# Three-layer field-interaction network on gathered embeddings with a three-layer top MLP

A Trainium2 kernel in raw Bass, and a series of changes to it. Each change is traced through the code, then its result is given.

The GpSimd engine gathers 24 embedding rows per sample for four tiles of 128 samples, and each row is split into three bf16 parts that the tensor engine transposes into PSUM, from where they are copied into `x0t`. Work then runs over eight pairs, each with two halves of 32 samples: selection matmuls replicate rows into `ring`, the vector engine multiplies them into `z1a`, `z1b` and `z2`, and matmuls reduce these into `x1_ps` and `x2_ps`. Between the first two layers the scalar engine copies x1 out of PSUM into `x1q`, and the sync engine spreads it by DMA over the 128 partitions of `bx`, which has one slot per pair parity. A third interaction layer works through `x2t`, `bd` and `g_sb`, and the top MLP finishes in `ring`, `x1_ps`, `x2_ps` and `ps6`. Counting semaphores such as `z_ready`, `x1_done`, `b_copied` and `b_ready` order every hand-over and every reuse of a buffer.

## The inputs

The reference program's inputs, by name, type and shape:

~~~text
dense_ctx: float32 [512, 16]
ids: int32 [512, 24]
tbl_0: float32 [1000, 16]
tbl_1: float32 [1000, 16]
tbl_2: float32 [1000, 16]
tbl_3: float32 [1000, 16]
tbl_4: float32 [125000, 16]
tbl_5: float32 [1250, 16]
tbl_6: float32 [1000, 16]
tbl_7: float32 [1000, 16]
tbl_8: float32 [1250, 16]
tbl_9: float32 [1250, 16]
tbl_10: float32 [1000, 16]
tbl_11: float32 [12500, 16]
tbl_12: float32 [12500, 16]
tbl_13: float32 [125000, 16]
tbl_14: float32 [1000, 16]
tbl_15: float32 [1000, 16]
tbl_16: float32 [12500, 16]
tbl_17: float32 [12500, 16]
tbl_18: float32 [1000, 16]
tbl_19: float32 [1000, 16]
tbl_20: float32 [125000, 16]
tbl_21: float32 [12500, 16]
tbl_22: float32 [1250, 16]
tbl_23: float32 [125000, 16]
W_top1: float32 [208, 512]
b_top1: float32 [512]
W_top2: float32 [512, 256]
b_top2: float32 [256]
W_top3: float32 [256, 1]
L0_rec_W0: float32 [576, 64]
L0_rec_W1: float32 [1536, 64]
L0_rec_W2: float32 [1536, 64]
~~~

## The kernel

This version passes the check below.

~~~python
from contextlib import ExitStack
import numpy as np
import concourse.bass as bass
from concourse import mybir
B, F, D = 512, 24, 16
H = 64
PARTS = 3
XR = PARTS * F
TILES = B // 128
PAIRS = 2 * TILES
HB = 32
N = HB * D
LAST = TILES - 1
KD = F // 2 + 1
KC = 5
C1 = -(-KD // KC)
U2 = 8
V2 = 16
I2, J2 = F // U2, H // V2
QH = H // 32
GB = 8
GP = HB // GB
GC = (F + 1) * GB
M1, M2 = 512, 256
Q1, Q2 = M1 // 128, M2 // 128
WARM = 40
def dlrm_tower(nc, ids, tables, dense_t, w0a, w0b, w1, w2, wt1, bt1, wt2, bt2, wt3,
               sel_a1, sel_b1, sel_x0, sel_n, eye_f, eye_b, mask, out):
    f32, bf16, i32 = mybir.dt.float32, mybir.dt.bfloat16, mybir.dt.int32
    ALU, ACT, AX = mybir.AluOpType, mybir.ActivationFunctionType, mybir.AxisListType
    L1_OPS, OPS = 3, 3 + 2 * I2
    SLOTS = [(0, 1), (2, 3), (0, 1), (2,), (3,), (0,), (1,), (2,), (3,)]
    def ops(p, idx):
        if isinstance(p, int) and p == -1:
            return idx + 1
        n = p * OPS + (idx + L1_OPS + 1)
        return n - L1_OPS if isinstance(p, int) and p == PAIRS - 1 else n
    def slot_free(p, idx):
        first, last = isinstance(p, int) and p <= 0, isinstance(p, int) and p == PAIRS - 1
        if idx in (0, 1):
            if first:
                return None if p == -1 else ops(-1, 2)
            return ops(p - 1, (6, 8)[idx])
        if idx == 2:
            return ops(p, 0)
        if idx in (3, 4):
            return ops(p - 1, 8) if last else ops(p, 1)
        if idx in (5, 6):
            return ops(p - 1, 6) if last else ops(p, 2)
        return ops(p, idx - 4)
    AUX6 = ["T1", "X0n_e", "X2T_e", "G1_e", "X0n_o", "X2T_o", "G1_o"]
    AUX7 = ["T0", "A1_e0", "A1_e1", "G0_e", "A1_o0", "A1_o1", "G0_o"]
    PRE6, PRE7 = 3, 3
    B_COPIES = 16 * 3
    def aux6(t, name):
        order = [x for x in AUX6 if x[0] != "T"] if isinstance(t, int) else AUX6
        return t * len(AUX6) + (PRE6 + order.index(name) + 1)
    def aux7(t, name):
        order = [x for x in AUX7 if x[0] == "G"] if isinstance(t, int) else AUX7
        return t * len(AUX7) + (PRE7 + order.index(name) + 1)
    with ExitStack() as ctx:
        def sb(name, shape, dt=f32):
            return ctx.enter_context(nc.sbuf_tensor(name, shape, dt))
        def psum(name, shape):
            return ctx.enter_context(nc.psum_tensor(name, shape, f32))
        def sem(name):
            return ctx.enter_context(nc.semaphore(name))
        ids_sb = sb("ids_sb", [128, TILES, F], i32)
        w0a_sb = sb("w0a_sb", [128, C1, H])
        w0b_sb = sb("w0b_sb", [128, C1, H])
        w0_sb = sb("w0_sb", [128, C1, H])
        w1_sb = sb("w1_sb", [128, I2, J2, H])
        w2_sb = sb("w2_sb", [128, F, H])
        wt1a_sb = sb("wt1a_sb", [128, M1])
        wt1b_sb = sb("wt1b_sb", [H + D, M1])
        wt2_sb = sb("wt2_sb", [128, Q1, M2])
        wt3_sb = sb("wt3_sb", [128, Q2])
        bt1_sb = sb("bt1_sb", [128, Q1])
        bt2_sb = sb("bt2_sb", [128, Q2])
        sel_a1_sb = sb("sel_a1_sb", [XR, 128], bf16)
        sel_b1_sb = sb("sel_b1_sb", [XR, C1, 128], bf16)
        sel_x0_sb = sb("sel_x0_sb", [XR, I2, 128], bf16)
        sel_n_sb = sb("sel_n_sb", [XR, F], bf16)
        eye_f_sb = sb("eye_f_sb", [128, 128])
        eye_b_sb = sb("eye_b_sb", [128, 128], bf16)
        mask_sb = sb("mask_sb", [128, GB])
        emb = sb("emb", [128, TILES, F, D])
        rest = sb("rest", [128, D, F])
        parts = sb("parts", [128, D, PARTS, F], bf16)
        x0t = sb("x0t", [XR, PAIRS * 2 * N], bf16)
        a1 = sb("a1", [128, 2, 2, N])
        z1a = sb("z1a", [128, 2, 2, N])
        z1b = sb("z1b", [128, 2, N])
        x1q = sb("x1q", [32, 2, QH, N])
        bx = sb("bx", [128, 2, 2, J2, N])
        z2 = sb("z2", [128, I2, 2, J2, N])
        x2_sb = sb("x2_sb", [128, N])
        x2t = sb("x2t", [128, GP, 128])
        bd = sb("bd", [128, 2 * GP, F + 1, GB])
        g_sb = sb("g_sb", [128, F + 1, PAIRS, HB])
        s1 = sb("s1", [128, PAIRS, HB])
        in_a = sb("in_a", [128, PAIRS, 2, HB])
        in_b = sb("in_b", [H + D, PAIRS, 2, HB])
        h1 = z2[:, 0, 0]
        h2 = z2[:, 0, 1, 0:Q2]
        y_sb = sb("y_sb", [1, B])
        ring = psum("ring", [128, 4, N])
        x1_ps = psum("x1_ps", [128, N])
        x2_ps = psum("x2_ps", [128, N])
        ps6 = psum("ps6", [128, N])
        ps7 = psum("ps7", [128, N])
        ids_in = sem("ids_in")
        consts_in = sem("consts_in")
        w0_in = sem("w0_in")
        w_in = sem("w_in")
        gathers_issued = sem("gathers_issued")
        rows_landed = sem("rows_landed")
        split_step = sem("split_step")
        parts_ready = sem("parts_ready")
        w0_ready = sem("w0_ready")
        reps_ready = sem("reps_ready")
        z_ready = sem("z_ready")
        x1_done = sem("x1_done")
        l2_done = sem("l2_done")
        s1_ready = sem("s1_ready")
        b_copied = sem("b_copied")
        b_quadrant = sem("b_quadrant")
        b_ready = sem("b_ready")
        aux6_full, aux6_free = sem("aux6_full"), sem("aux6_free")
        aux7_full, aux7_free = sem("aux7_full"), sem("aux7_free")
        x0t_ready = sem("x0t_ready")
        x0t_half = sem("x0t_half")
        a1_ready = sem("a1_ready")
        bd_ready = sem("bd_ready")
        sum_cols = sem("sum_cols")
        x2_copied = sem("x2_copied")
        x2t_ready = sem("x2t_ready")
        g_ready = sem("g_ready")
        z3_done = sem("z3_done")
        in_ready_v, in_ready_a = sem("in_ready_v"), sem("in_ready_a")
        z3_ready = sem("z3_ready")
        h1_done = sem("h1_done")
        h1_ready_v, h1_ready_a = sem("h1_ready_v"), sem("h1_ready_a")
        h2_done = sem("h2_done")
        h2_ready_v, h2_ready_a = sem("h2_ready_v"), sem("h2_ready_a")
        y_done, y_ready, y_out = sem("y_done"), sem("y_ready"), sem("y_out")
        block = ctx.enter_context(nc.Block())
        def split(builder, engine, e, t):
            hi, mid, lo = (parts[:, :, k, :] for k in range(PARTS))
            builder.tensor_copy(hi, e).then_inc(split_step, 1)
            engine.wait_ge(split_step, 3 * t + 1)
            builder.tensor_tensor(rest[:], e, hi, ALU.subtract).then_inc(split_step, 1)
            engine.wait_ge(split_step, 3 * t + 2)
            builder.tensor_copy(mid, rest[:]).then_inc(split_step, 1)
            engine.wait_ge(split_step, 3 * t + 3)
            builder.tensor_tensor(lo, rest[:], mid, ALU.subtract).then_inc(parts_ready, 1)
        def x0t_pieces(t, part, bank):
            at = x0t[:, t * 4 * N:(t + 1) * 4 * N] if isinstance(t, int) else x0t[:, bass.ds(t * (4 * N), 4 * N)]
            dst = at.rearrange("r (q d b) -> r q d b", q=4, b=HB)[:, :, 8 * part:8 * part + 8]
            src = bank[:].bitcast(bf16)[0:XR, :].rearrange("r (d q b) -> r q d b", q=4, b=HB)
            return [(dst[:, q], src[:, q]) for q in range(4)]
        @block.sync
        def _(sp):
            sp.dma_start(ids_sb[:], ids).then_inc(ids_in, 16)
            for dst, src in ((eye_b_sb, eye_b), (sel_a1_sb, sel_a1), (sel_b1_sb, sel_b1), (sel_x0_sb, sel_x0)):
                sp.dma_start(dst[:], src).then_inc(consts_in, 16)
            for dst, src in ((w0a_sb, w0a), (w0b_sb, w0b)):
                sp.dma_start(dst[:], src).then_inc(w0_in, 16)
            for dst, src in ((w1_sb[:], w1), (sel_n_sb[:], sel_n), (mask_sb[:], mask), (eye_f_sb[:], eye_f),
                             (w2_sb[0:H], w2), (w2_sb[H:2 * H], w2),
                             (wt1a_sb[:], wt1[0:128]), (wt1b_sb[:], wt1[128:2 * H + H + D]),
                             (wt2_sb[:], wt2), (wt3_sb[:], wt3), (bt1_sb[:], bt1), (bt2_sb[:], bt2),
                             (in_b[H:H + D].rearrange("p a s b -> p (a s b)"), dense_t)):
                sp.dma_start(dst, src).then_inc(w_in, 16)
            for p in range(PAIRS):
                if p:
                    sp.wait_ge(b_ready, B_COPIES * p)
                if p >= 2:
                    sp.wait_ge(z_ready, ops(p - 2, OPS - 1))
                sp.wait_ge(b_copied, p + 1)
                for half in range(2):
                    for u in range(2):
                        sp.dma_start(bx[u * V2:(u + 1) * V2, p % 2, :, half::2], x1q[half * V2:(half + 1) * V2])\
                            .then_inc(b_quadrant, 16)
                sp.wait_ge(b_quadrant, 64 * (p + 1))
                for q in range(1, 4):
                    sp.dma_start(bx[32 * q:32 * (q + 1), p % 2], bx[0:32, p % 2]).then_inc(b_ready, 16)
            sp.wait_ge(y_ready, 1)
            sp.dma_start(out, y_sb[:]).then_inc(y_out, 16)
            sp.wait_ge(y_out, 16)
        @block.gpsimd
        def _(pool):
            pool.wait_ge(ids_in, 16)
            for t in range(TILES):
                for f in range(F):
                    nc.gpsimd.indirect_dma_start(
                        out=emb[:, t, f, :], out_offset=None, in_=tables[f][:, :],
                        in_offset=bass.IndirectOffsetOnAxis(ap=ids_sb[:, t, f:f + 1], axis=0),
                    ).then_inc(rows_landed, 16)
                    if (t, f) == (0, F - 4):
                        pool.sem_inc(gathers_issued, 1)
                pool.wait_ge(rows_landed, 16 * F * (t + 1))
                if t:
                    pool.wait_ge(x0t_ready, 2 * t)
                    split(nc.gpsimd, pool, emb[:, t].rearrange("p f d -> p d f"), t)
        @block.vector
        def _(dve):
            def layer1(p, idx, q):
                if idx == 0:
                    if not (isinstance(p, int) and p == -1):
                        dve.wait_ge(x1_done, p + 1)
                    dve.wait_ge(a1_ready, p * 2 + 4)
                dve.wait_ge(reps_ready, ops(p, idx))
                b = SLOTS[idx][0]
                if idx < 2:
                    left = a1[:, q, idx].rearrange("p (a n) -> p a n", a=1).to_broadcast([128, 2, N])
                    nc.vector.tensor_tensor(z1a[:, idx], ring[:, b:b + 2], left, ALU.mult).then_inc(z_ready, 1)
                else:
                    nc.vector.tensor_tensor(z1b[:], ring[:, b:b + 2], a1[:, q], ALU.mult).then_inc(z_ready, 1)
            def layer2(p, i, s, q):
                if i == 0 and s == 0:
                    dve.wait_ge(b_ready, p * B_COPIES + B_COPIES)
                if s == 0 and not (isinstance(p, int) and p == 0):
                    dve.wait_ge(l2_done, p * I2 + (i + 1 - I2))
                idx = L1_OPS + 2 * i + s
                dve.wait_ge(reps_ready, ops(p, idx))
                b = SLOTS[idx][0]
                x0 = ring[:, b:b + 1].to_broadcast([128, J2, N])
                nc.vector.tensor_tensor(z2[:, i, s], x0, bx[:, q, s], ALU.mult).then_inc(z_ready, 1)
            def sum_x1(p):
                dve.wait_ge(b_copied, p + 1)
                at = s1[:, p] if isinstance(p, int) else s1[:, bass.ds(p, 1)].rearrange("p a b -> p (a b)")
                nc.vector.reduce_sum(at, x1_ps[:].rearrange("p (d b) -> p b d", b=HB), AX.X).then_inc(s1_ready, 1)
            def period(p, q, last=False):
                if not last:
                    for idx in range(L1_OPS):
                        layer1(p, idx, 1 - q)
                for i in range(I2):
                    for s in range(2):
                        layer2(p, i, s, q)
                    if i == 0 and not last:
                        sum_x1(p + 1)
            dve.wait_ge(w_in, 16 * 13)
            for q in range(2 * GP):
                last_col = nc.vector.tensor_copy(bd[:, q, F, :], mask_sb[:])
            last_col.then_inc(sum_cols, 1)
            dve.wait_ge(w0_in, 32)
            nc.vector.tensor_tensor(w0_sb[:], w0a_sb[:], w0b_sb[:], ALU.add).then_inc(w0_ready, 1)
            dve.wait_ge(rows_landed, 16 * F)
            split(nc.vector, dve, emb[:, 0].rearrange("p f d -> p d f"), 0)
            dve.wait_ge(aux6_full, 1)
            for dst, src in x0t_pieces(0, 1, ps6):
                cp = nc.vector.tensor_copy(dst, src)
            cp.then_inc(x0t_half, 1)
            dve.wait_ge(x0t_half, 1)
            dve.sem_inc(aux6_free, 1)
            dve.sem_inc(x0t_ready, 1)
            def a1_copy(q):
                dve.wait_ge(aux6_full, 2 + q)
                nc.vector.tensor_copy(a1[:, q, 1], ps6[:]).then_inc(aux6_free, 1)
                dve.wait_ge(aux6_free, 2 + q)
                dve.sem_inc(a1_ready, 1)
            a1_copy(0)
            for idx in range(L1_OPS):
                layer1(-1, idx, 0)
            a1_copy(1)
            sum_x1(0)
            period(0, 0)
            with dve.Fori(0, LAST) as t:
                period(t * 2 + 1, 1)
                period(t * 2 + 2, 0)
            period(PAIRS - 1, 1, last=True)
            for s in range(2):
                nc.vector.tensor_copy(in_a[0:H, :, s, :], s1[s * H:(s + 1) * H])
            dve.wait_ge(g_ready, 2 * PAIRS)
            for s in range(2):
                cp = nc.vector.tensor_copy(in_a[H:2 * H, :, s, :], g_sb[s * H:(s + 1) * H, F])
            cp.then_inc(in_ready_v, 1)
            for s, bank in enumerate((x1_ps, x2_ps)):
                dve.wait_ge(in_ready_a, s + 1)
                z3 = in_b[0:H, :, s, :]
                nc.vector.tensor_tensor(z3, bank[H:2 * H, 0:PAIRS * HB].rearrange("p (a b) -> p a b", b=HB), z3,
                                        ALU.add).then_inc(z3_ready, 1)
            for q in range(1, Q1, 2):
                dve.wait_ge(h1_done, q + 1)
                nc.vector.tensor_scalar(h1[:, q], ring[:, q], bt1_sb[:, q:q + 1], 0.0,
                                        ALU.add, ALU.max).then_inc(h1_ready_v, 1)
            dve.wait_ge(h2_done, 2)
            nc.vector.tensor_scalar(h2[:, 1], x2_ps[:], bt2_sb[:, 1:2], 0.0, ALU.add, ALU.max)\
                .then_inc(h2_ready_v, 1)
            dve.wait_ge(y_done, 1)
            nc.vector.tensor_copy(y_sb[:], ps6[0:1, :]).then_inc(y_ready, 1)
        @block.tensor
        def _(pe):
            def cols(p, s):
                return x0t[:, p * (2 * N) + s * N:p * (2 * N) + (s + 1) * N] if isinstance(p, int) else \
                    x0t[:, bass.ds(p * (2 * N) + s * N, N)]
            def select(dst, sel, p, s):
                return nc.tensor.matmul(dst, sel, cols(p, s), start=True, stop=True)
            def reps(p, idx):
                free = slot_free(p, idx)
                if free is not None:
                    pe.wait_ge(z_ready, free)
                if idx < 2:
                    todo = [(sel_b1_sb[:, c], idx) for c in range(2)]
                elif idx == 2:
                    todo = [(sel_b1_sb[:, 2], s) for s in range(2)]
                else:
                    i, s = divmod(idx - L1_OPS, 2)
                    todo = [(sel_x0_sb[:, i], s)]
                for b, (sel, s) in zip(SLOTS[idx], todo):
                    mm = select(ring[:, b], sel, p + 1 if idx < L1_OPS else p, s)
                mm.then_inc(reps_ready, 1)
            def halves(acc, w, z, first, final):
                for s in range(2):
                    mm = nc.tensor.matmul(acc[s * H:(s + 1) * H, :], w, z(s), start=first, stop=final)
                return mm
            def main1(p, c):
                if c == 0:
                    pe.wait_ge(z_ready, ops(p, 1))
                    if not (isinstance(p, int) and p == -1):
                        pe.wait_ge(s1_ready, p + 1)
                if c == 2:
                    pe.wait_ge(z_ready, ops(p, 2))
                mm = halves(x1_ps, w0_sb[:, c], lambda s: z1b[:, s] if c == 2 else z1a[:, s, c], c == 0, c == 2)
                if c == 2:
                    mm.then_inc(x1_done, 1)
            def main2(p, i, j):
                if j == 0:
                    pe.wait_ge(z_ready, ops(p, L1_OPS + 2 * i + 1))
                    if i == 0 and not (isinstance(p, int) and p == 0):
                        pe.wait_ge(x2_copied, p * 1)
                mm = halves(x2_ps, w1_sb[:, i, j], lambda s: z2[:, i, s, j],
                            (i, j) == (0, 0), (i, j) == (I2 - 1, J2 - 1))
                if j == J2 - 1:
                    mm.then_inc(l2_done, 1)
            def transposes(tiles, part, count):
                bank, free = ((ps7, aux7_free), (ps6, aux6_free))[part]
                pe.wait_ge(parts_ready, tiles)
                if not (isinstance(count, int) and count == 1):
                    pe.wait_ge(free, count - 1)
                for d in range(8):
                    tp = nc.tensor.transpose(bank[:].bitcast(bf16)[0:XR, d * 128:(d + 1) * 128],
                                             parts[:, 8 * part + d].rearrange("p a f -> p (a f)"), eye_b_sb[:])
                tp.then_inc((aux7_full, aux6_full)[part], 1)
            def left_factor(p, s, count, parts_in, bank=7):
                bank, full, free = (ps7, aux7_full, aux7_free) if bank == 7 else (ps6, aux6_full, aux6_free)
                pe.wait_ge(x0t_ready, parts_in)
                pe.wait_ge(free, count - 1)
                select(bank[:], sel_a1_sb[:], p, s).then_inc(full, 1)
            def x0_by_column(p, count):
                pe.wait_ge(aux6_free, count - 1)
                for s in range(2):
                    for g in range(GP):
                        by_group = x0t[:].rearrange("r (m g) -> r g m", g=GP)[:, g]
                        at = p * (2 * 128) + s * 128
                        c = by_group[:, at:at + 128] if isinstance(p, int) else by_group[:, bass.ds(at, 128)]
                        q = s * GP + g
                        mm = nc.tensor.matmul(ps6[:, q * F:(q + 1) * F], c, sel_n_sb[:], start=True, stop=True)
                mm.then_inc(aux6_full, 1)
            def x2_by_column(p, count):
                pe.wait_ge(x2_copied, p + 1)
                pe.wait_ge(aux6_free, count - 1)
                for g in range(GP):
                    c = x2_sb[:].rearrange("r (m g) -> r g m", g=GP)[:, g]
                    tp = nc.tensor.transpose(ps6[:, g * 128:(g + 1) * 128], c, eye_f_sb[:])
                tp.then_inc(aux6_full, 1)
            def outer_sums(p, count6, count7):
                pe.wait_ge(x2t_ready, p + 1)
                pe.wait_ge(bd_ready, p + 1)
                for g in range(GP):
                    if g == 0:
                        pe.wait_ge(aux7_free, count7 - 1)
                    if g == 2:
                        pe.wait_ge(aux6_free, count6 - 1)
                    bank = (ps7, ps6)[g // 2]
                    at = (g % 2) * GC
                    for s in range(2):
                        mm = nc.tensor.matmul(bank[s * H:(s + 1) * H, at:at + GC], x2t[:, g, s * H:(s + 1) * H],
                                              bd[:, s * GP + g].rearrange("p f b -> p (f b)"),
                                              start=True, stop=True)
                    if g == 1:
                        mm.then_inc(aux7_full, 1)
                    if g == 3:
                        mm.then_inc(aux6_full, 1)
            def early(p, t, x, last=False):
                if not last:
                    reps(p, 1)
                main2(p - 1, 1, 2)
                if not last:
                    reps(p, 2)
                main2(p - 1, 1, 3)
                reps(p, 3)
                reps(p, 4)
                if not last:
                    main1(p, 0)
                reps(p, 5)
                reps(p, 6)
                if not last:
                    main1(p, 1)
                    main1(p, 2)
                main2(p - 1, 2, 0)
                main2(p - 1, 2, 1)
                reps(p, 7)
                main2(p - 1, 2, 2)
                main2(p - 1, 2, 3)
                reps(p, 8)
                x2_by_column(p - 1, aux6(t, "X2T_" + x))
                main2(p, 0, 0)
                outer_sums(p - 1, aux6(t, "G1_" + x), aux7(t, "G0_" + x))
            def late(p, t, x, last=False):
                main2(p, 0, 1)
                if x == "e" and not last:
                    transposes(t + 2, 0, aux7(t, "T0"))
                    transposes(t + 2, 1, aux6(t, "T1"))
                main2(p, 0, 2)
                main2(p, 0, 3)
                if not last:
                    left_factor(p + 2, 0, aux7(t, "A1_%s0" % x), t * 2 + 4)
                    reps(p + 1, 0)
                main2(p, 1, 0)
                if not last:
                    left_factor(p + 2, 1, aux7(t, "A1_%s1" % x), t * 2 + 4)
                x0_by_column(p, aux6(t, "X0n_" + x))
                main2(p, 1, 1)
            pe.wait_ge(consts_in, 16 * 4)
            pe.wait_ge(gathers_issued, 1)
            for _ in range(WARM):
                nc.tensor.matmul(x2_ps[:, 0:128], eye_b_sb[:], eye_b_sb[:], start=True, stop=True)
            transposes(1, 0, 1)
            transposes(1, 1, 1)
            left_factor(0, 0, 2, 2)
            left_factor(0, 1, 2, 2, bank=6)
            for idx in range(L1_OPS):
                reps(-1, idx)
            pe.wait_ge(w0_ready, 1)
            for c in range(C1):
                main1(-1, c)
            left_factor(1, 0, 3, 2)
            left_factor(1, 1, 3, 2, bank=6)
            for idx in range(5):
                reps(0, idx)
            main1(0, 0)
            reps(0, 5)
            reps(0, 6)
            main1(0, 1)
            main1(0, 2)
            reps(0, 7)
            reps(0, 8)
            pe.wait_ge(w_in, 16 * 13)
            main2(0, 0, 0)
            with pe.Fori(0, LAST) as t:
                late(t * 2, t, "e")
                early(t * 2 + 1, t, "e")
                late(t * 2 + 1, t, "o")
                early(t * 2 + 2, t, "o")
            p = PAIRS - 1
            late(p - 1, LAST, "e", last=True)
            early(p, LAST, "e", last=True)
            late(p, LAST, "o", last=True)
            main2(p, 1, 2)
            main2(p, 1, 3)
            for j in range(J2):
                main2(p, 2, j)
            x2_by_column(p, aux6(LAST, "X2T_o"))
            outer_sums(p, aux6(LAST, "G1_o"), aux7(LAST, "G0_o"))
            pe.wait_ge(g_ready, 2 * PAIRS)
            for f in range(0, F, 2):
                for odd in range(2):
                    for s, bank in enumerate((x1_ps, x2_ps)):
                        mm = nc.tensor.matmul(bank[odd * H:(odd + 1) * H, 0:PAIRS * HB],
                                              w2_sb[s * H:(s + 1) * H, f + odd],
                                              g_sb[s * H:(s + 1) * H, f + odd].rearrange("p a b -> p (a b)"),
                                              start=(f == 0), stop=(f == F - 2))
            mm.then_inc(z3_done, 1)
            pe.wait_ge(in_ready_v, 1)
            for q in range(Q1):
                nc.tensor.matmul(ring[:, q], wt1a_sb[:, q * 128:(q + 1) * 128],
                                 in_a[:].rearrange("p a s b -> p (a s b)"), start=True, stop=False)
            pe.wait_ge(z3_ready, 2)
            for q in range(Q1):
                nc.tensor.matmul(ring[:, q], wt1b_sb[:, q * 128:(q + 1) * 128],
                                 in_b[:].rearrange("p a s b -> p (a s b)"), start=False, stop=True)\
                    .then_inc(h1_done, 1)
            for m, bank in enumerate((x1_ps, x2_ps)):
                for q in range(Q1):
                    if m == 0:
                        pe.wait_ge((h1_ready_a, h1_ready_v)[q % 2], q // 2 + 1)
                    mm = nc.tensor.matmul(bank[:], wt2_sb[:, q, m * 128:(m + 1) * 128], h1[:, q],
                                          start=(q == 0), stop=(q == Q1 - 1))
                mm.then_inc(h2_done, 1)
            for m in range(Q2):
                pe.wait_ge((h2_ready_a, h2_ready_v)[m], 1)
                mm = nc.tensor.matmul(ps6[0:1, :], wt3_sb[:, m:m + 1], h2[:, m], start=(m == 0), stop=(m == Q2 - 1))
            mm.then_inc(y_done, 1)
        @block.scalar
        def _(act):
            def copy(dst, src):
                return nc.scalar.activation(dst, src, ACT.Copy)
            def x0t_copy(t, part, count):
                bank, full, free = ((ps7, aux7_full, aux7_free), (ps6, aux6_full, aux6_free))[part]
                act.wait_ge(full, count)
                for dst, src in x0t_pieces(t, part, bank):
                    cp = copy(dst, src)
                cp.then_inc(free, 1)
                act.wait_ge(free, count)
                act.sem_inc(x0t_ready, 1)
            def a1_copy(parity, s, count):
                act.wait_ge(aux7_full, count)
                copy(a1[:, parity, s], ps7[:]).then_inc(aux7_free, 1)
                act.wait_ge(aux7_free, count)
                act.sem_inc(a1_ready, 1)
            def b_copy(p):
                act.wait_ge(x1_done, p + 1)
                if not (isinstance(p, int) and p == 0):
                    act.wait_ge(b_ready, p * B_COPIES)
                for s in range(2):
                    for h in range(QH):
                        at = s * H + h * 32
                        cp = copy(x1q[:, s, h], x1_ps[at:at + 32, :])
                cp.then_inc(b_copied, 1)
            def bd_build(t, p, name):
                act.wait_ge(aux6_full, aux6(t, name))
                for b in range(GB):
                    cp = nc.scalar.activation(bd[:, :, 0:F, b], ps6[:, 0:2 * GP * F].rearrange("p (q f) -> p q f", f=F),
                                              ACT.Copy, scale=mask_sb[:, b:b + 1])
                cp.then_inc(aux6_free, 1)
                act.wait_ge(aux6_free, aux6(t, name))
                act.sem_inc(bd_ready, 1)
            def x2_copy(p):
                act.wait_ge(l2_done, p * I2 + I2)
                copy(x2_sb[:], x2_ps[:]).then_inc(x2_copied, 1)
            def x2t_copy(t, name):
                act.wait_ge(aux6_full, aux6(t, name))
                copy(x2t[:].rearrange("p g c -> p (g c)"), ps6[:]).then_inc(aux6_free, 1)
                act.wait_ge(aux6_free, aux6(t, name))
                act.sem_inc(x2t_ready, 1)
            def g_copy(t, p, odd):
                x = "eo"[odd]
                for part, (bank, full, free, count) in enumerate((
                        (ps7, aux7_full, aux7_free, aux7(t, "G0_" + x)), (ps6, aux6_full, aux6_free, aux6(t, "G1_" + x)))):
                    act.wait_ge(full, count)
                    src = bank[:, 0:2 * GC].rearrange("p (g f b) -> p f b g", g=2, b=GB)
                    dst = g_sb[:].rearrange("p f a (b g) -> p f (a b) g", g=GP)
                    dst = dst[:, :, p * GB:(p + 1) * GB] if isinstance(p, int) else dst[:, :, bass.ds(p * GB, GB)]
                    dst = dst[:, :, :, 2 * part:2 * part + 2]
                    copy(dst, src).then_inc(free, 1)
                    act.wait_ge(free, count)
                    act.sem_inc(g_ready, 1)
            def early(p, t, odd, last=False):
                if not last:
                    b_copy(p + 1)
                x2_copy(p - 1)
                x2t_copy(t, "X2T_" + "eo"[odd])
                g_copy(t, p - 1, odd)
            def late(p, t, odd, last=False):
                x = "eo"[odd]
                if not last:
                    if not odd:
                        x0t_copy(t + 1, 0, aux7(t, "T0"))
                        x0t_copy(t + 1, 1, aux6(t, "T1"))
                    for s in range(2):
                        a1_copy(odd, s, aux7(t, "A1_%s%d" % (x, s)))
                bd_build(t, p, "X0n_" + x)
            x0t_copy(0, 0, 1)
            a1_copy(0, 0, 2)
            b_copy(0)
            a1_copy(1, 0, 3)
            b_copy(1)
            act.wait_ge(w_in, 16 * 13)
            act.wait_ge(sum_cols, 1)
            with act.Fori(0, LAST) as t:
                late(t * 2, t, 0)
                early(t * 2 + 1, t, 0)
                late(t * 2 + 1, t, 1)
                early(t * 2 + 2, t, 1)
            late(PAIRS - 2, LAST, 0, True)
            early(PAIRS - 1, LAST, 0, last=True)
            late(PAIRS - 1, LAST, 1, True)
            x2_copy(PAIRS - 1)
            x2t_copy(LAST, "X2T_o")
            g_copy(LAST, PAIRS - 1, 1)
            act.wait_ge(z3_done, 1)
            for s, bank in enumerate((x1_ps, x2_ps)):
                copy(in_b[0:H, :, s, :], bank[0:H, 0:PAIRS * HB].rearrange("p (a b) -> p a b", b=HB))\
                    .then_inc(in_ready_a, 1)
            for q in range(0, Q1, 2):
                act.wait_ge(h1_done, q + 1)
                nc.scalar.activation(h1[:, q], ring[:, q], ACT.Relu, bias=bt1_sb[:, q:q + 1])\
                    .then_inc(h1_ready_a, 1)
            act.wait_ge(h2_done, 1)
            nc.scalar.activation(h2[:, 0], x1_ps[:], ACT.Relu, bias=bt2_sb[:, 0:1]).then_inc(h2_ready_a, 1)
def _field_pairs():
    rows = []
    for c in range(C1):
        for p in range(128):
            k, f = c * KC + p // F, p % F
            ok = p < KC * F and (k < KD - 1 or (k == KD - 1 and f < F // 2))
            rows.append((f, (f + k) % F) if ok else None)
    return rows
def kernel(**inputs):
    import ml_dtypes
    import concourse.bacc as _bacc
    from concourse.bass_utils import run_bass_kernel_spmd as _run
    x = {k: np.asarray(v) for k, v in inputs.items()}
    bf = ml_dtypes.bfloat16
    w0 = x["L0_rec_W0"]
    w0a = np.zeros((C1 * 128, H), w0.dtype)
    w0b = np.zeros((C1 * 128, H), w0.dtype)
    sel_b1 = np.zeros((F, C1, 128), bf)
    for r, fh in enumerate(_field_pairs()):
        if fh is None:
            continue
        f, h = fh
        w0a[r] = w0[f * F + h]
        if f != h:
            w0b[r] = w0[h * F + f]
        sel_b1[h, r // 128, r % 128] = 1
    by_block = lambda w: np.ascontiguousarray(w.reshape(C1, 128, H).transpose(1, 0, 2))
    w1 = x["L0_rec_W1"].reshape(I2, U2, J2, V2, H).transpose(1, 3, 0, 2, 4).reshape(128, I2, J2, H)
    w2 = x["L0_rec_W2"].reshape(F, H, H).transpose(1, 0, 2)
    sel_a1 = np.zeros((F, 128), bf)
    sel_x0 = np.zeros((F, I2, 128), bf)
    for p in range(KC * F):
        sel_a1[p % F, p] = 1
    for i in range(I2):
        for p in range(128):
            sel_x0[U2 * i + p // V2, i, p] = 1
    three = lambda a: np.concatenate([a] * PARTS, axis=0)
    mask = np.zeros((128, GB), np.float32)
    for p in range(128):
        mask[p, p % GB] = 1
    arrays = {
        "ids": x["ids"].reshape(TILES, 128, F).transpose(1, 0, 2),
        "dense_t": x["dense_ctx"].T,
        "w0a": by_block(w0a), "w0b": by_block(w0b), "w1": w1, "w2": w2,
        "wt1": x["W_top1"], "bt1": x["b_top1"].reshape(Q1, 128).T,
        "wt2": x["W_top2"].reshape(Q1, 128, M2).transpose(1, 0, 2), "bt2": x["b_top2"].reshape(Q2, 128).T,
        "wt3": x["W_top3"].reshape(Q2, 128).T,
        "sel_a1": three(sel_a1), "sel_b1": three(sel_b1), "sel_x0": three(sel_x0),
        "sel_n": three(np.eye(F, dtype=bf)), "eye_f": np.eye(128, dtype=np.float32),
        "eye_b": np.eye(128, dtype=bf), "mask": mask,
    }
    for f in range(F):
        arrays[f"tbl_{f}"] = x[f"tbl_{f}"]
    arrays = {k: np.ascontiguousarray(v) for k, v in arrays.items()}
    nc = _bacc.Bacc("TRN2", target_bir_lowering=False, num_devices=1)
    aps = {k: nc.dram_tensor(k, v.shape, mybir.dt.from_np(v.dtype), kind="ExternalInput").ap()
           for k, v in arrays.items()}
    out = nc.dram_tensor("y", (B, 1), mybir.dt.float32, kind="ExternalOutput").ap()
    tables = [aps.pop(f"tbl_{f}") for f in range(F)]
    dlrm_tower(nc, tables=tables, out=out.rearrange("b o -> o b"), **aps)
    r = _run(nc, [arrays], core_ids=[0])
    return r.results[0]["y"]
~~~

## The check

Each version is built for the chip and then run in the instruction-level simulator with its race detector on. The run must end, and the outputs must be finite and agree with the reference within bounds. A version can fail by a data race (a PSUM bank conflict among them), a semaphore race, a deadlock, NaN or inf, wrong values, a read of memory that it has not written, or a refusal by the build. The simulator fills memory that was never written with NaN and refuses most reads of bytes that still belong to an earlier tile.

## Change 1, to the kernel above

~~~diff
--- before.py
+++ after.py
@@ -17,7 +17,6 @@
 U2 = 8
 V2 = 16
 I2, J2 = F // U2, H // V2
-QH = H // 32
 GB = 8
 GP = HB // GB
 GC = (F + 1) * GB
@@ -25,7 +24,7 @@
 Q1, Q2 = M1 // 128, M2 // 128
 WARM = 40
 def dlrm_tower(nc, ids, tables, dense_t, w0a, w0b, w1, w2, wt1, bt1, wt2, bt2, wt3,
-               sel_a1, sel_b1, sel_x0, sel_n, eye_f, eye_b, mask, out):
+               sel_a1, sel_b1, sel_x0, sel_n, eye_f, eye_b, mask, x1_rows, out):
     f32, bf16, i32 = mybir.dt.float32, mybir.dt.bfloat16, mybir.dt.int32
     ALU, ACT, AX = mybir.AluOpType, mybir.ActivationFunctionType, mybir.AxisListType
     L1_OPS, OPS = 3, 3 + 2 * I2
@@ -91,7 +90,7 @@
         a1 = sb("a1", [128, 2, 2, N])
         z1a = sb("z1a", [128, 2, 2, N])
         z1b = sb("z1b", [128, 2, N])
-        x1q = sb("x1q", [32, 2, QH, N])
+        x1_sb = sb("x1_sb", [128, N])
         bx = sb("bx", [128, 2, 2, J2, N])
         z2 = sb("z2", [128, I2, 2, J2, N])
         x2_sb = sb("x2_sb", [128, N])
@@ -124,8 +123,8 @@
         l2_done = sem("l2_done")
         s1_ready = sem("s1_ready")
         b_copied = sem("b_copied")
-        b_quadrant = sem("b_quadrant")
-        b_ready = sem("b_ready")
+        x1_stored = sem("x1_stored_0"), sem("x1_stored_1")
+        b_ready = sem("b_ready_0"), sem("b_ready_1")
         aux6_full, aux6_free = sem("aux6_full"), sem("aux6_free")
         aux7_full, aux7_free = sem("aux7_full"), sem("aux7_free")
         x0t_ready = sem("x0t_ready")
@@ -174,17 +173,18 @@
                 sp.dma_start(dst, src).then_inc(w_in, 16)
             for p in range(PAIRS):
                 if p:
-                    sp.wait_ge(b_ready, B_COPIES * p)
+                    sp.wait_ge(b_ready[0], 16 * p)
+                    sp.wait_ge(b_ready[1], 16 * p)
                 if p >= 2:
                     sp.wait_ge(z_ready, ops(p - 2, OPS - 1))
                 sp.wait_ge(b_copied, p + 1)
-                for half in range(2):
-                    for u in range(2):
-                        sp.dma_start(bx[u * V2:(u + 1) * V2, p % 2, :, half::2], x1q[half * V2:(half + 1) * V2])\
-                            .then_inc(b_quadrant, 16)
-                sp.wait_ge(b_quadrant, 64 * (p + 1))
-                for q in range(1, 4):
-                    sp.dma_start(bx[32 * q:32 * (q + 1), p % 2], bx[0:32, p % 2]).then_inc(b_ready, 16)
+                for s in range(2):
+                    sp.dma_start(x1_rows[p, s].rearrange("v j n -> j v n"), x1_sb[s * H:(s + 1) * H])\
+                        .then_inc(x1_stored[s], 16)
+                for s in range(2):
+                    sp.wait_ge(x1_stored[s], 16 * (p + 1))
+                    src = x1_rows[p, s:s + 1].rearrange("a v j n -> a v (j n)").to_broadcast([U2, V2, J2 * N])
+                    sp.dma_start(bx[:, p % 2, s], src).then_inc(b_ready[s], 16)
             sp.wait_ge(y_ready, 1)
             sp.dma_start(out, y_sb[:]).then_inc(y_out, 16)
             sp.wait_ge(y_out, 16)
@@ -218,8 +218,8 @@
                 else:
                     nc.vector.tensor_tensor(z1b[:], ring[:, b:b + 2], a1[:, q], ALU.mult).then_inc(z_ready, 1)
             def layer2(p, i, s, q):
-                if i == 0 and s == 0:
-                    dve.wait_ge(b_ready, p * B_COPIES + B_COPIES)
+                if i == 0:
+                    dve.wait_ge(b_ready[s], p * 16 + 16)
                 if s == 0 and not (isinstance(p, int) and p == 0):
                     dve.wait_ge(l2_done, p * I2 + (i + 1 - I2))
                 idx = L1_OPS + 2 * i + s
@@ -513,12 +513,9 @@
             def b_copy(p):
                 act.wait_ge(x1_done, p + 1)
                 if not (isinstance(p, int) and p == 0):
-                    act.wait_ge(b_ready, p * B_COPIES)
-                for s in range(2):
-                    for h in range(QH):
-                        at = s * H + h * 32
-                        cp = copy(x1q[:, s, h], x1_ps[at:at + 32, :])
-                cp.then_inc(b_copied, 1)
+                    for s in range(2):
+                        act.wait_ge(x1_stored[s], p * 16)
+                copy(x1_sb[:], x1_ps[:]).then_inc(b_copied, 1)
             def bd_build(t, p, name):
                 act.wait_ge(aux6_full, aux6(t, name))
                 for b in range(GB):
@@ -648,7 +645,8 @@
     aps = {k: nc.dram_tensor(k, v.shape, mybir.dt.from_np(v.dtype), kind="ExternalInput").ap()
            for k, v in arrays.items()}
     out = nc.dram_tensor("y", (B, 1), mybir.dt.float32, kind="ExternalOutput").ap()
+    x1_rows = nc.dram_tensor("x1_rows", (PAIRS, 2, V2, J2, N), mybir.dt.float32).ap()
     tables = [aps.pop(f"tbl_{f}") for f in range(F)]
-    dlrm_tower(nc, tables=tables, out=out.rearrange("b o -> o b"), **aps)
+    dlrm_tower(nc, tables=tables, x1_rows=x1_rows, out=out.rearrange("b o -> o b"), **aps)
     r = _run(nc, [arrays], core_ids=[0])
     return r.results[0]["y"]
~~~

The change replaces the seven SBUF-to-SBUF copies per pair that fill `bx` with a store of `x1_sb` to the DRAM tensor `x1_rows` and a broadcast load per half, with semaphores per half. Two things are to be checked: whether both DMAs put row `j * V2 + v` at `bx` partition `u * V2 + v`, column `j`, and whether `x1_stored` and `b_ready` order every reuse of `x1_sb` and `bx`.

`main1` leaves half `s` of x1 in partitions `s * H` to `s * H + 63` of `x1_ps`, and `copy(x1_sb[:], x1_ps[:])` keeps that layout. The store walks `x1_rows[p, s]` as (4, 16, 512) in the order `j v n`, so row `j * 16 + v` lands at `[v, j]`. The load walks 8 repeats of (16, 2048) against the 128 partitions of `bx[:, p % 2, s]`. Repeat `u`, row `v` meets partition `u * 16 + v`, with `j` as column, which is the order of `w1`.

`b_copy(p)` overwrites `x1_sb` only after both `x1_stored[s]` reach `p * 16`, the full count of all earlier stores. Each load waits for `16 * (p + 1)`, and every pair has its own `x1_rows[p]`.

Each `b_ready[s]` gains 16 per pair. The sync engine waits for `16 * p` on both, so one load per semaphore is in flight, and `layer2` waits for `p * 16 + 16`. Slot `p % 2` is refilled after `z_ready` reaches `ops(p - 2, OPS - 1)`, or 9(p - 2) + 12, the last product of pair p - 2.

Verdict: it passes the check.

Result: the version passed the check.

## Change 2, to the kernel above

~~~diff
--- before.py
+++ after.py
@@ -51,7 +51,7 @@
     AUX6 = ["T1", "X0n_e", "X2T_e", "G1_e", "X0n_o", "X2T_o", "G1_o"]
     AUX7 = ["T0", "A1_e0", "A1_e1", "G0_e", "A1_o0", "A1_o1", "G0_o"]
     PRE6, PRE7 = 3, 3
-    B_COPIES = 16 * 3
+    B_COPIES = 16 * 2
     def aux6(t, name):
         order = [x for x in AUX6 if x[0] != "T"] if isinstance(t, int) else AUX6
         return t * len(AUX6) + (PRE6 + order.index(name) + 1)
@@ -179,12 +179,10 @@
                     sp.wait_ge(z_ready, ops(p - 2, OPS - 1))
                 sp.wait_ge(b_copied, p + 1)
                 for half in range(2):
-                    for u in range(2):
-                        sp.dma_start(bx[u * V2:(u + 1) * V2, p % 2, :, half::2], x1q[half * V2:(half + 1) * V2])\
-                            .then_inc(b_quadrant, 16)
-                sp.wait_ge(b_quadrant, 64 * (p + 1))
-                for q in range(1, 4):
-                    sp.dma_start(bx[32 * q:32 * (q + 1), p % 2], bx[0:32, p % 2]).then_inc(b_ready, 16)
+                    src = x1q[half * V2:(half + 1) * V2].rearrange("(a v) s h n -> a v s h n", a=1)\
+                        .to_broadcast([U2, V2, 2, QH, N])
+                    sp.dma_start(bx[:, p % 2, :, half::2].rearrange("(u v) s h n -> u v s h n", v=V2), src)\
+                        .then_inc(b_ready, 16)
             sp.wait_ge(y_ready, 1)
             sp.dma_start(out, y_sb[:]).then_inc(y_out, 16)
             sp.wait_ge(y_out, 16)
~~~

The change fills all 128 partitions of `bx` with two broadcast DMAs straight from `x1q`, one per `half`, and lowers `B_COPIES` to `16 * 2`. Two things are to be checked: whether every wait on `b_ready` matches the two increments per pair, and whether `src` and the rearranged `bx` view reach the intended partitions although a non-leading dimension steps partitions.

Each pair issues two DMAs, one per `half`, and each ends in `.then_inc(b_ready, 16)`, so `b_ready` gains 32 per pair. `B_COPIES` is 32. The sync engine waits for `B_COPIES * p`, `layer2` for `p * B_COPIES + B_COPIES`, and `b_copy` for `p * B_COPIES`, each a full count. The semaphore arithmetic holds.

`x1q` is an SBUF tensor of 32 partitions, and `x1q[half * V2:(half + 1) * V2]` takes 16 of them as its leading dimension. `rearrange("(a v) s h n -> a v s h n", a=1)` splits that dimension, so `a` leads and `v`, now second, steps partitions. The Trainium skill's DMA page says the partition comes from dim 0 only and later steps run inside one partition's row. A view of a raw Bass SBUF tensor such as `x1q` that moves partitions into a second dimension would therefore mis-address, and `rearrange` refuses to form it.

The `bx` view `"(u v) s h n -> u v s h n"` splits its partitions in the same way. `src` is formed one statement earlier, in the first trip, so construction stops there.

Verdict: the build refuses it.

Result: the version was refused by the build.

~~~text
AssertionError: Cannot rearrange SBTensorHandle or PSumTensorHandle across different partitions
  line 650, in kernel: dlrm_tower(nc, tables=tables, out=out.rearrange("b o -> o b"), **aps)
  line 162, in dlrm_tower: @block.sync
  line 182, in _: src = x1q[half * V2:(half + 1) * V2].rearrange("(a v) s h n -> a v s h n", a=1)\
~~~

## Change 3, to the kernel above

~~~diff
--- before.py
+++ after.py
@@ -113,7 +113,6 @@
         consts_in = sem("consts_in")
         w0_in = sem("w0_in")
         w_in = sem("w_in")
-        gathers_issued = sem("gathers_issued")
         rows_landed = sem("rows_landed")
         split_step = sem("split_step")
         parts_ready = sem("parts_ready")
@@ -197,8 +196,6 @@
                         out=emb[:, t, f, :], out_offset=None, in_=tables[f][:, :],
                         in_offset=bass.IndirectOffsetOnAxis(ap=ids_sb[:, t, f:f + 1], axis=0),
                     ).then_inc(rows_landed, 16)
-                    if (t, f) == (0, F - 4):
-                        pool.sem_inc(gathers_issued, 1)
                 pool.wait_ge(rows_landed, 16 * F * (t + 1))
                 if t:
                     pool.wait_ge(x0t_ready, 2 * t)
@@ -424,7 +421,7 @@
                 x0_by_column(p, aux6(t, "X0n_" + x))
                 main2(p, 1, 1)
             pe.wait_ge(consts_in, 16 * 4)
-            pe.wait_ge(gathers_issued, 1)
+            pe.wait_ge(rows_landed, 16 * (F - 4))
             for _ in range(WARM):
                 nc.tensor.matmul(x2_ps[:, 0:128], eye_b_sb[:], eye_b_sb[:], start=True, stop=True)
             transposes(1, 0, 1)
~~~

The change removes `gathers_issued` and makes the tensor engine wait for `rows_landed` to reach `16 * (F - 4)` before its warm-up matmuls. Two things are to be checked: whether that threshold on `rows_landed` is a sound wait while all `F` gathers of the first tile share the semaphore in flight, and whether nothing after it on the tensor engine relies on it for the contents of `emb`.

For tile 0 the loop issues `F` = 24 gathers, each with `.then_inc(rows_landed, 16)`. The GpSimd engine waits on that semaphore only after the loop, for `16 * F * (t + 1)` = 384. All 24 gathers can thus be in flight on one semaphore. The Trainium skill's DMA page says each SWDGE transfer collects its 16 as separate increments from 16 engines, and that a later transfer's increments can fill an earlier one's count.

The tensor engine now waits for `16 * (F - 4)` = 320, twenty gathers' worth out of twenty-four. Gathers 0 to 19 can supply it, and so can 4 to 23 while 0 to 3 are outstanding. The value names no particular set of completions, which makes the wait a semaphore race.

After it come warm-up matmuls on `eye_b_sb`, covered by `consts_in` at 64. `transposes(1, 0, 1)` reads `parts` behind `parts_ready`, which `split` raises after the vector engine's own wait for 384. No contents of `emb` hang on the new wait, so a chip would compute the same values; the check's race rule is broken all the same.

Verdict: it fails with a semaphore race.

Result: the version failed with a semaphore race.

~~~text
SemaphoreRace: PE (I-734) waits for semaphore $104 rows_landed >= 320, which can be met by Pool (I-165) (incremented it to 16), Pool (I-168) (incremented it to 32), Pool (I-171) (incremented it to 48), Pool (I-174) (incremented it to 64), Pool (I-177) (incremented it to 80), Pool (I-180) (incremented it to 96), Pool (I-183) (incremented it to 112), Pool (I-186) (incremented it to 128), Pool (I-189) (incremented it to 144), Pool (I-192) (incremented it to 160), Pool (I-195) (incremented it to 176), Pool (I-198) (incremented it to 192), Pool (I-201) (incremented it to 208), Pool (I-204) (incremented it to 224), Pool (I-207) (incremented it to 240), Pool (I-210) (incremented it to 256), Pool (I-213) (incremented it to 272), Pool (I-216) (incremented it to 288), Pool (I-219) (incremented it to 304), Pool (I-222) (incremented it to 320) and also by Pool (I-177) (incremented it to 80), Pool (I-180) (incremented it to 96), Pool (I-183) (incremented it to 112), Pool (I-186) (incremented it to 128), Pool (I-189) (incremented it to 144), Pool (I-192) (incremented it to 160), Pool (I-195) (incremented it to 176), Pool (I-198) (incremented it to 192), Pool (I-201) (incremented it to 208), Pool (I-204) (incremented it to 224), Pool (I-207) (incremented it to 240), Pool (I-210) (incremented it [cut]
~~~
